# A change to a kernel

A Trainium2 kernel in Tile for eight cores. Each change is traced through the code before it is run; then its result is given, and at the end why.

## The inputs

From the reference program:

~~~python
kernel_name = 'mk_recurrent_d1_jaxref_r2_e43003'
_drawn_inputs = setup_float32
def setup_float32(seed: int=0):
    np.random.seed(seed)
    _w = jnp.asarray
    def _L0_attn_setup():
        import jax, jax.numpy as jnp
        import numpy as np
        B, C, L = (64, 256, 2048)
        key = jax.random.key(0)
        x = jax.random.normal(key, (B, C, L), dtype=jnp.float32)
        return {'x': x}
    _L0_attn_in = _L0_attn_setup()
    def _L0_ffn_setup():
        import jax, jax.numpy as jnp
        import numpy as np
        def sparsemax(z):
            E = z.shape[-1]
            z_sorted = -jnp.sort(-z, axis=-1)
            z_cum = jnp.cumsum(z_sorted, axis=-1)
            k = jnp.arange(1, E + 1, dtype=z.dtype)
            support = 1.0 + k * z_sorted > z_cum
            k_z = jnp.sum(support, axis=-1, keepdims=True)
            tau_sum = jnp.take_along_axis(z_cum, k_z.astype(jnp.int32) - 1, axis=-1)
            tau = (tau_sum - 1.0) / k_z.astype(z.dtype)
            return jnp.maximum(z - tau, 0.0)
        key = jax.random.key(0)
        ks = jax.random.split(key, 6)
        B, S, D_IN, D_OUT, E, R = (8, 1024, 2048, 2048, 8, 16)
        x = jax.random.normal(ks[0], (B, S, D_IN), dtype=jnp.float32)
        W_base = jax.random.normal(ks[1], (D_OUT, D_IN), dtype=jnp.float32) * D_IN ** (-0.5)
        b_base = jax.random.normal(ks[2], (D_OUT,), dtype=jnp.float32) * 0.01
        W_router = jax.random.normal(ks[3], (E, D_IN), dtype=jnp.float32) * D_IN ** (-0.5)
        b_router = jnp.zeros((E,), dtype=jnp.float32)
        lora_A = jax.random.normal(ks[4], (E, D_IN, R), dtype=jnp.float32) * D_IN ** (-0.5)
        lora_B = jnp.zeros((E, R, D_OUT), dtype=jnp.float32)
        return {'x': x, 'W_base': W_base, 'b_base': b_base, 'W_router': W_router, 'b_router': b_router, 'lora_A': lora_A, 'lora_B': lora_B}
    _L0_ffn_in = _L0_ffn_setup()
    _d = {'L0_attn_x': _L0_attn_in['x'], 'L0_ffn_W_base': _L0_ffn_in['W_base'], 'L0_ffn_b_base': _L0_ffn_in['b_base'], 'L0_ffn_W_router': _L0_ffn_in['W_router'], 'L0_ffn_b_router': _L0_ffn_in['b_router'], 'L0_ffn_lora_A': _L0_ffn_in['lora_A'], 'L0_ffn_lora_B': _L0_ffn_in['lora_B']}
    _x0 = _d['L0_attn_x']
    _d['L0_attn_x'] = jax.random.normal(jax.random.fold_in(jax.random.key(0), 1), (2, 2048, 2048), dtype=_x0.dtype)
    del _x0
    return _d
def setup_float32(seed=0):
    import zlib
    import numpy as np
    out = dict(_drawn_inputs(seed))
    spreads = {'L0_ffn_b_router': (0.0, 0.658), 'L0_ffn_lora_B': (0.0, 0.1)}
    factors = {'L0_ffn_b_base': 8.0}
    for name, (base, spread) in spreads.items():
        noise = np.random.default_rng([zlib.crc32(name.encode()), seed]).standard_normal(out[name].shape)
        drawn = base * np.exp(spread * noise) if base else spread * noise
        out[name] = jnp.asarray(drawn.astype(out[name].dtype))
    for name, factor in factors.items():
        out[name] = (out[name] * factor).astype(out[name].dtype)
    return out
def setup_inputs():
    return {k: jnp.asarray(v).astype(jnp.bfloat16) for k, v in setup_float32(0).items()}
~~~

## The kernel

This version passes the check below.

~~~python
from concourse import mybir, bass
from concourse.libnrt import PhysicalAddress, get_dma_mask_from_physical, logical_to_physical_core_id
BF = mybir.dt.bfloat16
F32 = mybir.dt.float32
I32 = mybir.dt.int32
ACT = mybir.ActivationFunctionType
ALU = mybir.AluOpType
AX = mybir.AxisListType
ET = mybir.EngineType
P = 128
D = 2048
KT = 16
NQ = 4
QW = 512
JW = 64
NT = 4
E = 8
R = 16
EPS = 1e-5
def input_shard_spec():
    return {"L0_attn_x": (None, ("core_a", "core_b", "hbm"), None)}
def kernel(tc, ins, outs):
    nc = tc.nc
    x_d = ins["L0_attn_x"]
    W_d = ins["L0_ffn_W_base"]
    b_d = ins["L0_ffn_b_base"]
    Wr_d = ins["L0_ffn_W_router"]
    br_d = ins["L0_ffn_b_router"]
    A_d = ins["L0_ffn_lora_A"]
    B_d = ins["L0_ffn_lora_B"]
    out = outs[0]
    out_v = out.rearrange("n (r ct p) (q c) -> n ct q p r c", r=8, ct=2, q=NQ)
    groups = [list(range(8))]
    class Pinned:
        def __init__(self, engine):
            self._engine = engine
        def __getattr__(self, name):
            call = getattr(self._engine, name)
            def issue(*args, **kwargs):
                return tc.keep_in_program_order(call(*args, **kwargs))
            return issue
    V, S, T, G, L = Pinned(nc.vector), Pinned(nc.scalar), Pinned(nc.tensor), Pinned(nc.gpsimd), Pinned(nc.sync)
    def last_on(engine):
        return next(i for i in reversed(nc.cur_bb.bb.instructions) if i.engine == engine)
    def gate(ins, dep):
        tc.add_manual_dep(
            ins.ins, dep.ins.name,
            mybir.DependencyInfo(mybir.DependencyClass.Sync, mybir.DependencyReason.DATA), reason="load order",
        )
    with (
        tc.sbuf_pool(name="const", bufs=1) as cp,
        tc.sbuf_pool(name="big", bufs=1) as big,
        tc.sbuf_pool(name="work", bufs=4) as wk,
        tc.sbuf_pool(name="small", bufs=1) as sm,
        tc.psum_pool(name="pt", bufs=2) as pt_pool,
        tc.psum_pool(name="ph", bufs=1) as ph_pool,
        tc.psum_pool(name="pg", bufs=1) as pg_pool,
        tc.psum_pool(name="pm", bufs=4) as pm_pool,
        tc.tile_pool(name="dram", bufs=1, space=bass.MemoryType.DRAM) as dp,
    ):
        idb = cp.tile([P, P], BF, name="idb")
        G.memset(idb[:], 1.0)
        G.affine_select(
            out=idb[:], in_=idb[:], pattern=[[-1, P]], base=0, channel_multiplier=1,
            compare_op=ALU.is_equal, fill=0.0,
        )
        idf = cp.tile([P, P], F32, name="idf")
        G.memset(idf[:], 1.0)
        G.affine_select(
            out=idf[:], in_=idf[:], pattern=[[-1, P]], base=0, channel_multiplier=1,
            compare_op=ALU.is_equal, fill=0.0,
        )
        nhalf = sm.tile([P, 1], F32, name="nhalf")
        G.memset(nhalf[:], -0.5)
        ones1 = sm.tile([P, 1], BF, name="ones1")
        V.memset(ones1[:], 1.0)
        smask = sm.tile([P, NT, E], F32, name="smask")
        V.memset(smask[:], 1.0)
        V.memset(smask[:, :, 0:1], 0.0)
        invk = sm.tile([P, NT, E], F32, name="invk")
        for e in range(E):
            V.memset(invk[:, :, e:e + 1], 1.0 / (e + 1))
        ones_r = sm.tile([1, P], BF, name="ones_r")
        V.memset(ones_r[:], 1.0)
        warm = sm.tile([P, 1], F32, name="warm")
        V.memset(warm[:], 0.0)
        epsq = sm.tile([P, 1], F32, name="epsq")
        V.memset(epsq[:], 0.25 * EPS)
        wz = sm.tile([P, QW], BF, name="wz")
        V.memset(wz[:], 0.0)
        pwarm = pg_pool.tile([P, QW], F32, name="pg")
        def spin(count):
            for _ in range(count):
                T.matmul(pwarm[:], wz[:, 0:P], wz[:], start=True, stop=True)
        sts = [sm.tile([P, 4, 6], F32, name=f"st{t}") for t in range(NT)]
        for t in (1, 2, 3):
            V.memset(sts[t][:, 3, 0:1], 512.0)
        ORDER = [0, 2, 1, 3]
        stage = big.tile([P, 2, D], BF, name="stage")
        land = big.tile([P, 3 * D], BF, name="land")
        w_nat = [stage[0:JW, 0, :], stage[0:JW, 1, :], land[0:JW, 2 * D:], land[JW:P, 2 * D:]]
        x_sb = [big.tile([P, D], BF, name=f"x{t}") for t in range(NT)]
        def load_x(q, t):
            n, ct = divmod(t, 2)
            return q.dma_start(out=x_sb[t][:], in_=x_d[n, ct * P:(ct + 1) * P, :])
        def load_w(eng, pid, q):
            return eng.dma_start(out=w_nat[q], in_=W_d[bass.ds(pid * JW + q * QW, JW), :])
        for h in range(2):
            L.dma_start(out=x_sb[0][:, h * 1024:(h + 1) * 1024], in_=x_d[0, 0:P, h * 1024:(h + 1) * 1024])
        apid = nc.scalar.partition_id()
        load_w(S, apid, 0)
        load_w(S, apid, 1)
        load_x(S, 2)
        S.activation(warm[:], warm[:], ACT.Abs_reciprocal_sqrt, bias=epsq[:], scale=0.25)
        pid = nc.sync.partition_id()
        a_nat = land[:, 0:D].rearrange("p (e k r) -> p e k r", e=E, k=KT)
        r_nat = sm.tile([P, E, KT], BF, name="r_nat")
        br_bc = sm.tile([P, E], BF, name="br_bc")
        wsend = [big.tile([P, KT, JW], BF, name=f"wsend{q}") for q in range(NQ)]
        wT = [big.tile([P, 8, KT, JW], BF, name=f"wT{q}") for q in range(NQ)]
        g_sb = sm.tile([P, 2 * KT], F32, name="g_sb")
        gall = sm.tile([P, 8, 2 * KT], F32, name="gall")
        NSB = 2
        rdr = [dp.tile([7, P, QW], BF, name=f"rdr{i}") for i in range(3)]
        rsb = [big.tile([P, 7, QW], BF, name=f"rsb{i}") for i in range(NSB)]
        xn = [big.tile([P, D], BF, name=f"xn{t}") for t in range(NT)]
        xT = big.tile([P, KT, NT * P], BF, name="xT")
        mvs = [sm.tile([P, 2], F32, name=f"mv{t}") for t in range(NT)]
        rst = [sm.tile([P, 1], F32, name=f"rst{t}") for t in range(NT)]
        sums = [sm.tile([P, 2], F32, name=f"sums{t}") for t in range(NT)]
        negm = [sm.tile([P, 1], F32, name=f"negm{t}") for t in range(NT)]
        def transposes(src):
            ps = [pt_pool.tile([P, 8, P], BF, name="pt") for half in range(2)]
            for half in range(2):
                for kk in range(8):
                    T.transpose(ps[half][:, kk, :], src[:, half * 8 + kk, :], idb[:])
            return ps
        def w_transpose(q, k0, k1, pool, name):
            ps = pool.tile([P, k1 - k0, JW], BF, name=name)
            src = w_nat[q].rearrange("p (d k) -> p k d", k=KT)
            for k in range(k0, k1):
                T.transpose(ps[:, k - k0, :], src[:, k, :], idb[0:JW, 0:JW])
            return ps
        def w_transpose23(half):
            src = land[:, 2 * D:].rearrange("p (d k) -> p k d", k=KT)
            ps = pt_pool.tile([P, 8, P], BF, name="pt")
            for kk in range(8):
                T.transpose(ps[:, kk, :], src[:, half * 8 + kk, :], idb[:])
            return ps
        def w_evac23(ps):
            for half in range(2):
                for q in (2, 3):
                    S.mul(wsend[q][:, half * 8:(half + 1) * 8, :], ps[half][:, :, (q - 2) * JW:(q - 1) * JW], 0.5)
        def w_evac(q, ps, base, cuts):
            for k0, k1 in zip(cuts, cuts[1:]):
                ev = S.mul(wsend[q][:, k0:k1, :], ps[:, k0 - base:k1 - base, :], 0.5)
            return ev
        def x_transpose(t):
            return transposes(xn[t][:].rearrange("p (d k) -> p k d", k=KT))
        def x_evac(t, ps, half, eng, k0=0, k1=8):
            dst = xT[:, half * 8 + k0:half * 8 + k1, t * P:(t + 1) * P]
            if eng is V:
                V.tensor_copy(out=dst, in_=ps[half][:, k0:k1, :])
            else:
                S.copy(out=dst, in_=ps[half][:, k0:k1, :])
        def bn(t, c):
            V.bn_stats(out=sts[t][:, c, :], in_=x_sb[t][:, c * 512:(c + 1) * 512])
        def bn_end(t, triples=8):
            V.bn_aggr(out=mvs[t][:], in_=sts[t][:].rearrange("p a b -> p (a b)")[:, 0:triples * 3])
            V.tensor_scalar(out=rst[t][:], in0=mvs[t][:, 1:2], scalar1=0.25, scalar2=0.25 * EPS, op0=ALU.mult, op1=ALU.add)
        def act_sum(t):
            S.activation(xn[t][:], x_sb[t][:], ACT.Copy, accum_out=sums[t][:, 0:1])
            S.mul(negm[t][:], sums[t][:, 0:1], -1.0 / D)
        def act_sq(t):
            S.activation(xn[t][:], x_sb[t][:], ACT.Square, bias=negm[t][:], accum_out=sums[t][:, 1:2])
        def act_end(t):
            V.tensor_scalar(out=mvs[t][:, 0:1], in0=negm[t][:], scalar1=-1.0, scalar2=None, op0=ALU.mult)
            V.tensor_scalar(out=rst[t][:], in0=sums[t][:, 1:2], scalar1=0.25 / D, scalar2=0.25 * EPS, op0=ALU.mult, op1=ALU.add)
        def rpow(t):
            G.tensor_tensor(out=rst[t][:], in0=rst[t][:], in1=nhalf[:], op=ALU.pow)
        def act_bn(t, c):
            cs = slice(c * 512, (c + 1) * 512)
            S.activation(xn[t][:, cs], x_sb[t][:, cs], ACT.Copy, scale=-1.0 / 512, accum_out=negm[t][:])
            S.activation(xn[t][:, cs], x_sb[t][:, cs], ACT.Square, bias=negm[t][:], accum_out=sts[t][:, c, 2:3])
            S.mul(sts[t][:, c, 1:2], negm[t][:], -1.0)
        def bn_end_act(t, triples=8):
            V.bn_aggr(out=mvs[t][:], in_=sts[t][:].rearrange("p a b -> p (a b)")[:, 0:triples * 3])
            S.activation(rst[t][:], mvs[t][:, 1:2], ACT.Abs_reciprocal_sqrt, bias=epsq[:], scale=0.25)
        def norm(t):
            for k in (slice(0, 8), slice(8, KT)):
                V.tensor_scalar(
                    out=xn[t][:].rearrange("p (d k) -> p d k", k=KT)[:, :, k], in0=x_sb[t][:].rearrange("p (d k) -> p d k", k=KT)[:, :, k],
                    scalar1=mvs[t][:, 0:1], scalar2=rst[t][:], op0=ALU.subtract, op1=ALU.mult,
                )
        h_sb = sm.tile([P, NT, E * R], F32, name="h_sb")
        z = sm.tile([P, NT, E], F32, name="z")
        zs = sm.tile([P, NT, E], F32, name="zs")
        zc = sm.tile([P, NT, E], F32, name="zc")
        tau = sm.tile([P, NT], F32, name="tau")
        wgt = sm.tile([P, NT, E], F32, name="wgt")
        hw = sm.tile([P, NT, E * R], BF, name="hw")
        hwT = cp.tile([P, NT, P], BF, name="hwT")
        acomb = cp.tile([P, KT, E * R + E], BF, name="acomb")
        def make_acomb():
            V.tensor_scalar(
                out=acomb[:, :, 0:E * R].rearrange("p k (e r) -> p k e r", e=E),
                in0=a_nat.rearrange("p e k r -> p k e r"), scalar1=0.5, scalar2=None, op0=ALU.mult,
            )
            V.tensor_scalar(
                out=acomb[:, :, E * R:], in0=r_nat[:].rearrange("p e k -> p k e"), scalar1=0.5, scalar2=None, op0=ALU.mult,
            )
        def lora_a(j):
            t = ORDER[j]
            ps = pg_pool.tile([P, E * R + E], F32, name="pg") if j == 1 else ph_pool.tile([P, E * R + E], F32, name="ph")
            for k in range(KT):
                T.matmul(ps[:], xT[:, k, t * P:(t + 1) * P], acomb[:, k, :], start=(k == 0), stop=(k == KT - 1))
            return ps
        def lora_evac(j, ps):
            V.tensor_copy(out=h_sb[:, j, :], in_=ps[:, 0:E * R])
            V.tensor_tensor(out=z[:, j, :], in0=ps[:, E * R:], in1=br_bc[:], op=ALU.add)
        def sparsemax(j0, j1):
            m = j1 - j0
            for j in range(j0, j1):
                V.max(out=zs[:, j, :], in_=z[:, j, :])
            sl = slice(j0, j1)
            V.tensor_tensor_scan(
                out=zc[:, sl].rearrange("p t e -> p (t e)"), data0=smask[:, sl].rearrange("p t e -> p (t e)"),
                data1=zs[:, sl].rearrange("p t e -> p (t e)"), initial=0.0, op0=ALU.mult, op1=ALU.add,
            )
            V.scalar_tensor_tensor(out=zc[:, sl], in0=zc[:, sl], scalar=-1.0, in1=invk[:, sl], op0=ALU.add, op1=ALU.mult)
            V.tensor_reduce(out=tau[:, sl], in_=zc[:, sl], axis=AX.X, op=ALU.max)
            V.tensor_tensor(out=wgt[:, sl], in0=z[:, sl], in1=tau[:, sl].unsqueeze(2).broadcast_to([P, m, E]), op=ALU.subtract)
            V.tensor_scalar(out=wgt[:, sl], in0=wgt[:, sl], scalar1=0.0, scalar2=None, op0=ALU.max)
            V.tensor_tensor(
                out=hw[:, sl].rearrange("p t (e r) -> p (t e) r", e=E),
                in0=h_sb[:, sl].rearrange("p t (e r) -> p (t e) r", e=E),
                in1=wgt[:, sl].rearrange("p t e -> p (t e)").unsqueeze(2).broadcast_to([P, m * E, R]),
                op=ALU.mult,
            )
        def hw_transpose(j0, j1):
            psh = pt_pool.tile([P, NT, P], BF, name="pt")
            for j in range(j0, j1):
                T.transpose(psh[:, j, :], hw[:, j, :], idb[:])
            V.tensor_copy(out=hwT[:, j0:j1], in_=psh[:, j0:j1, :])
        Dt = [big.tile([P, D], BF, name=f"D{ct}") for ct in range(2)]
        prods = {}
        def diff(ct):
            V.tensor_tensor(out=Dt[ct][:], in0=xn[2 + ct][:], in1=xn[ct][:], op=ALU.subtract)
        def prod(n, ct):
            prods[n, ct] = stage[:, n, :] if ct == 0 else land[:, n * D:(n + 1) * D]
            V.tensor_tensor(out=prods[n, ct], in0=xn[n * 2 + ct][:], in1=Dt[ct][:], op=ALU.mult)
        def main_w(ps, q, t, k0, k1, r0=0, r1=8, first=True):
            for k in range(k0, k1):
                T.matmul(
                    ps[:, r0 * JW:r1 * JW].rearrange("p (r j) -> p r j", r=r1 - r0), xT[:, k, t * P:(t + 1) * P],
                    wT[q][:, r0:r1, k, :], start=first and k == 0, stop=False,
                )
        def main_b(ps, q, t, r0=0, r1=8):
            T.matmul(
                ps[:, r0 * JW:r1 * JW], hwT[:, ORDER.index(t), :], B_sb[:, q * QW + r0 * JW:q * QW + r1 * JW],
                start=False, stop=True,
            )
        def pm():
            return pm_pool.tile([P, QW], F32, name="pm")
        def silu(ps, q, c0=0, c1=QW):
            f = wk.tile([P, QW], F32, name="f", bufs=3)
            V.tensor_tensor(out=f[:, c0:c1], in0=ps[:, c0:c1], in1=b_bc[:, q * QW + c0:q * QW + c1], op=ALU.add)
            g = wk.tile([P, QW], BF, name="g", bufs=6)
            S.activation(g[:, c0:c1], f[:, c0:c1], ACT.Silu)
            return g
        tsrc = [sm.tile([KT, 2], F32, name=f"tsrc{q}") for q in range(NQ)]
        tok = [sm.tile([KT, 8, 2], F32, name=f"tok{q}") for q in range(NQ)]
        qv = sm.tile([KT, 2, P], BF, name="qv")
        def q_bcast(q):
            qb = wk.tile([P, 2, QW], BF, name="qb", bufs=1)
            for n in range(2):
                ps = pt_pool.tile([P, QW], F32, name="pt")
                for kk in range(4):
                    T.matmul(ps[:, kk * P:(kk + 1) * P], idb[0:KT, q * 4 + kk:q * 4 + kk + 1].broadcast_to([KT, P]), qv[:, n, :], start=True, stop=True)
                S.copy(out=qb[:, n, :], in_=ps[:])
            return qb
        def make_s(q, t, qb):
            n, ct = divmod(t, 2)
            cs = slice(q * QW, (q + 1) * QW)
            pr = wk.tile([P, QW], BF, name="pr", bufs=2)
            V.tensor_tensor(out=pr[:], in0=qb[:, n, :], in1=Dt[ct][:, cs], op=ALU.mult)
            V.tensor_tensor(out=xn[t][:, cs], in0=xn[t][:, cs], in1=pr[:], op=ALU.add)
        def flat(q):
            return wT[q][:].rearrange("p r k j -> p (r k j)")
        def landing(i):
            q, j = divmod(i, NT)
            if q == 0:
                if j < 2:
                    return rsb[j], rsb[j][:]
                return rdr[j - 2], rdr[j - 2][:].rearrange("r p c -> p r c")
            half = j % 2
            if j < 2:
                return wT[q - 1], flat(q - 1)[:, half * 4096:half * 4096 + 7 * QW].rearrange("p (r c) -> p r c", r=7)
            if q == 3:
                return wT[0], flat(0)[:, half * 4096:half * 4096 + 7 * QW].rearrange("p (r c) -> p r c", r=7)
            if q == 2:
                return rsb[half], rsb[half][:]
            if half == 0:
                return land, land[:, 0:7 * QW].rearrange("p (r c) -> p r c", r=7)
            return rdr[2], rdr[2][:].rearrange("r p c -> p r c")
        def finish(cc, sem, q, t, g, c0=0, c1=QW, dest=None, local=None, late=()):
            n, ct = divmod(t, 2)
            o = wk.tile([P, QW], BF, name="o", bufs=4)
            oc, cs = slice(c0, c1), slice(q * QW + c0, q * QW + c1)
            V.tensor_tensor(out=o[:, oc], in0=g[:, oc], in1=xn[t][:, cs], op=ALU.mult)
            done = V.tensor_tensor(out=o[:, oc], in0=o[:, oc], in1=x_sb[t][:, cs], op=ALU.add)
            view = landing(q * NT + ORDER.index(t))[1][:, :, oc] if dest is None else dest
            cuts = {0: [1, 8], 1: [1, 7, 8], 2: [1, 3, 7, 8]}[len(late)]
            parts = list(zip(cuts, cuts[1:], [sem, *late]))
            for arm in tc.SwitchCoreId([ET.Pool, ET.SP], n=128):
                r = arm.logical % 8
                root = PhysicalAddress.from_phys(logical_to_physical_core_id(arm.logical - r, arm.node_id_4))
                if r:
                    mask = get_dma_mask_from_physical(arm.pa.phys, root.phys)
                    low, c = 0, 0
                    for bit in range(16):
                        if mask >> bit & 1 and c < 8:
                            low |= 1 << bit
                            c += 1
                    cc.remote_dma(view[:, r - 1, :], o[:, oc], remote_sem=next(s for lo, hi, s in parts if lo <= r < hi), pid=root.pnc, routing_id=root.rid, dma_engine_mask=low, local_sem=local)
                    if local is not None:
                        cc.wait_inc(local, 8, acquire_for_writing=[o[:, oc]])
                else:
                    nc.sync.dma_start(out=out_v[n, ct, q, :, 0, oc], in_=o[:, oc])
                    for lo, hi, part in parts:
                        cc.wait_inc(part, (hi - lo) * 8, acquire=[view[:, lo - 1:hi - 1, :]])
                        nc.sync.dma_start(out=out_v[n, ct, q, :, lo:hi, oc], in_=view[:, lo - 1:hi - 1, :])
            return done
        with tc.collective(
            replica_groups=groups,
            shared_outs=[b[:] for b in wT + rdr + rsb + tok + [gall, land]],
            sems=NQ + 6 + NQ + NQ * NT + 11,
        ) as cc:
            G_SEM, CREDIT, TILE = NQ + 5, NQ + 6, NQ + 6 + NQ
            def credit(q, release):
                for b in release:
                    V.memset(b, 0.0)
                V.memset(tsrc[q][:], 0.0)
                sem = cc.sems[CREDIT + q]
                with tc.issue_after(last_on(ET.Pool)):
                    inc = cc.remote_dma_broadcast_einops(tok[q][:], tsrc[q][:], remote_sem=sem, repeat="R p f -> S p R f")
                return sem, inc, tok[q]
            def take(c):
                cc.wait_inc(c[0], c[1], acquire=[c[2][:]], block_collective=True)
            def gather(dst, src, sem, buf):
                with tc.issue_after(last_on(ET.Pool)):
                    inc = cc.remote_dma_broadcast_einops(dst, src, remote_sem=sem, repeat="R p f -> S p R f")
                cc.wait_inc(sem, inc, acquire=[buf])
            def gather_w(q, k0=0, k1=KT, sem=None):
                dst = wT[q][:, :, k0:k1, :]
                gather(
                    dst.rearrange("p r k j -> p r (k j)"), wsend[q][:, k0:k1, :].rearrange("p k j -> p (k j)"),
                    cc.sems[q] if sem is None else sem, dst,
                )
            spin(7)
            wa = w_transpose(0, 0, 4, pt_pool, "pt")
            wb = w_transpose(0, 4, KT, pt_pool, "pt")
            w_evac(0, wa, 0, (0, 4))
            for c in range(4):
                bn(0, c)
            bn_end_act(0)
            w_ev = w_evac(0, wb, 4, (4, 8, KT))
            gather_w(0, 0, 4)
            for i, (k0, k1) in enumerate(((4, 8), (8, 12), (12, KT))):
                gather_w(0, k0, k1, cc.sems[NQ + i])
            b_bc = cp.tile([P, D], BF, name="b_bc")
            B_sb = cp.tile([P, D], BF, name="B_sb")
            gate(load_x(L, 1), w_ev)
            L.dma_start(out=a_nat, in_=A_d.rearrange("e (p k) r -> p e k r", p=P))
            L.dma_start(out=r_nat[:], in_=Wr_d.rearrange("e (p k) -> p e k", p=P))
            L.dma_start(out=br_bc[:], in_=br_d[:].unsqueeze(0).broadcast_to([P, E]))
            load_x(L, 3)
            load_w(L, pid, 2)
            load_w(L, pid, 3)
            L.dma_start(out=B_sb[:], in_=B_d.rearrange("e r o -> (e r) o"))
            L.dma_start(out=b_bc[:], in_=b_d[:].unsqueeze(0).broadcast_to([P, D]))
            w1 = w_transpose(1, 0, KT, ph_pool, "ph")
            spin(1)
            act_bn(2, 3)
            norm(0)
            x0 = x_transpose(0)
            spin(1)
            bn(2, 0)
            x_evac(0, x0, 0, V, 0, 4)
            x_evac(0, x0, 0, S, 4, 8)
            bn(2, 1)
            bn(2, 2)
            bn_end_act(2, 7)
            x_evac(0, x0, 1, S)
            norm(2)
            w_evac(1, w1, 0, (0, 8, KT))
            p00 = pm()
            main_w(p00, 0, 0, 0, 8)
            x2 = x_transpose(2)
            x_evac(2, x2, 0, V)
            x_evac(2, x2, 1, S)
            diff(0)
            prod(0, 0)
            main_w(p00, 0, 0, 8, KT)
            gather_w(1)
            act_bn(1, 3)
            for c in range(3):
                bn(1, c)
            bn_end_act(1, 7)
            S.activation(warm[:], warm[:], ACT.Silu)
            norm(1)
            make_acomb()
            p02 = pm()
            main_w(p02, 0, 2, 0, KT)
            act_bn(3, 3)
            bn(3, 0)
            x1 = x_transpose(1)
            x_evac(1, x1, 0, V)
            x_evac(1, x1, 1, S)
            l0 = lora_a(0)
            bn(3, 1)
            lora_evac(0, l0)
            bn(3, 2)
            bn_end(3, 7)
            rpow(3)
            prod(1, 0)
            wt0 = w_transpose23(0)
            lora_evac(1, lora_a(1))
            wt1 = w_transpose23(1)
            w_evac23([wt0, wt1])
            gather_w(2, 0, 12)
            norm(3)
            diff(1)
            lora_evac(2, lora_a(2))
            p01 = pm()
            main_w(p01, 0, 1, 0, 4)
            x3 = x_transpose(3)
            x_evac(3, x3, 0, S)
            x_evac(3, x3, 1, S)
            prod(0, 1)
            V.tensor_tensor(out=prods[0, 0], in0=prods[0, 0], in1=prods[0, 1], op=ALU.add)
            prod(1, 1)
            V.tensor_tensor(out=prods[1, 0], in0=prods[1, 0], in1=prods[1, 1], op=ALU.add)
            sparsemax(0, 3)
            psg = pg_pool.tile([P, 2, KT], F32, name="pg")
            def gram(n):
                for k in range(KT):
                    T.matmul(psg[:, n, k:k + 1], prods[n, 0][:, k * P:(k + 1) * P], ones1[:], start=True, stop=True)
            main_w(p01, 0, 1, 4, KT)
            gram(0)
            l3 = lora_a(3)
            p03 = pm()
            main_w(p03, 0, 3, 0, 2)
            gram(1)
            S.copy(out=g_sb[:], in_=psg[:].rearrange("p n k -> p (n k)"))
            gather(gall[:], g_sb[:], cc.sems[G_SEM], gall[:])
            gather_w(2, 12, KT, cc.sems[NQ + 3])
            gather_w(3)
            lora_evac(3, l3)
            main_w(p03, 0, 3, 2, 7)
            hw_transpose(0, 3)
            main_w(p03, 0, 3, 7, 9)
            gs = sm.tile([P, 2 * KT], F32, name="gs")
            V.tensor_reduce(out=gs[:], in_=gall[:].rearrange("p r f -> p f r"), axis=AX.X, op=ALU.add)
            psgt = pg_pool.tile([KT, 2, P], F32, name="pg")
            for n in range(2):
                T.transpose(psgt[:, n, :], gs[:, n * KT:(n + 1) * KT], idf[:])
            gt = sm.tile([KT, 2 * P], F32, name="gt")
            S.activation(gt[:], psgt[:].rearrange("k n f -> k (n f)"), ACT.Tanh, scale=0.125 / (D ** 0.5))
            sparsemax(3, 4)
            for n in range(2):
                V.tensor_scalar(
                    out=qv[:, n, :], in0=gt[:, n * P:(n + 1) * P], scalar1=0.25, scalar2=0.25 if n == 0 else -0.25,
                    op0=ALU.mult, op1=ALU.add,
                )
            q_dr = dp.tile([2, D], BF, name="q_dr")
            L.dma_start(out=q_dr[:].rearrange("n (k f) -> k n f", k=KT), in_=qv[:])
            L.dma_start(out=stage[:, 0:2, QW:], in_=q_dr[:, QW:].unsqueeze(0).broadcast_to([P, 2, D - QW]))
            main_b(p00, 0, 0)
            main_b(p02, 0, 2)
            main_b(p01, 0, 1)
            main_w(p03, 0, 3, 9, 12)
            hw_transpose(3, 4)
            qb = q_bcast(0)
            g00 = silu(p00, 0)
            main_w(p03, 0, 3, 12, KT)
            main_b(p03, 0, 3)
            g02 = silu(p02, 0)
            def put(j, t, g):
                make_s(0, t, qb)
                finish(cc, cc.sems[TILE + j], 0, t, g)
            put(0, 0, g00)
            g01 = silu(p01, 0)
            put(1, 2, g02)
            g03 = silu(p03, 0)
            c = credit(0, [])
            put(2, 1, g01)
            put(3, 3, g03)
            for q in range(1, NQ):
                qb = stage[:, 0:2, q * QW:(q + 1) * QW]
                take(c)
                for j, t in enumerate(ORDER):
                    sem = cc.sems[TILE + q * NT + j]
                    ps = pm()
                    if (q, j) == (NQ - 1, NT - 2):
                        take(c)
                    if q == NQ - 1 and j >= NT - 3:
                        extra = TILE + NQ * NT
                        for half in range(2):
                            i = (j - NT + 3) * 2 + half
                            c0, c1 = half * QW // 2, (half + 1) * QW // 2
                            if half:
                                ps = pm()
                            if i == 5:
                                T.matmul(ps[:, c0:c1], ones_r[:], b_bc[0:1, q * QW + c0:q * QW + c1], start=True, stop=False)
                            main_w(ps, q, t, 0, KT, half * 4, half * 4 + 4, first=i < 5)
                            main_b(ps, q, t, half * 4, half * 4 + 4)
                            if half == 0:
                                make_s(q, t, qb)
                            if i == 5:
                                g = wk.tile([P, QW], BF, name="g", bufs=6)
                                S.activation(g[:, c0:c1], ps[:, c0:c1], ACT.Silu)
                            else:
                                g = silu(ps, q, c0, c1)
                            flat_at = (flat(2)[:, 4096:], flat(2)[:, 6144:], flat(0), flat(0)[:, 4096:], land, flat(1))[i]
                            finish(
                                cc, cc.sems[extra + j - NT + 3] if half else sem, q, t, g, c0, c1,
                                flat_at[:, 0:7 * QW // 2].rearrange("p (r c) -> p r c", r=7), cc.sems[extra + 3 + i] if i < 5 else None,
                                {4: [cc.sems[extra + 8]], 5: [cc.sems[extra + 9], cc.sems[extra + 10]]}.get(i, []),
                            )
                        continue
                    main_w(ps, q, t, 0, KT)
                    main_b(ps, q, t)
                    make_s(q, t, qb)
                    g = silu(ps, q)
                    if j == NT - 1:
                        c = credit(q, [r[0:1, 0, 0:2] for r in rsb] if q == 1 else [])
                    finish(cc, sem, q, t, g)
                    if (q, j) == (NQ - 1, 0):
                        c = credit(q, [wT[0][0:1, 0, 0, 0:2], wT[0][0:1, 4, 0, 0:2], land[0:1, 0:2], wT[1][0:1, 0, 0, 0:2], wT[1][0:1, 4, 0, 0:2]])
~~~

## The check

Each version is built for the chip and then run in the instruction-level simulator with its race detector on. The run must end, and the outputs must be finite and agree with the reference within bounds. A version can fail by a data race, a semaphore race, a deadlock, NaN or inf, wrong values, a read of memory that it has not written, or a refusal by the build. The simulator fills memory that was never written with NaN and refuses most reads of bytes that still belong to an earlier tile. Tile gives a tile its slot at its first write; tiles of one tag take their slots in the order in which the code first writes them, while other ready work may be reordered; a deadlock over slots is found when the kernel is built. The race detector takes semaphore waits and drains, with what follows from them, as order. Queue order serves between TensorE's matmuls and transposes, except in the row-tile case below; on another engine it does not order a compute instruction's write after an earlier compute instruction's read, whatever the distance. It also counts as data races, when nothing orders them, two engines on one PSUM bank and 32-partition quadrant, reads included; two matmuls from different row tiles of one tiling mode into one bank and quadrant; and two Pool instructions in which different Q7 cores both read or both write the same 16 partitions, the cores being counted from each operand's start partition. A wait on an engine's compute instruction covers its earlier compute instructions. Most reads of SBUF or PSUM bytes last written under another tensor's name are refused, padding included.

## Change 1, to the kernel above

~~~diff
--- before.py
+++ after.py
@@ -303,6 +303,7 @@
             if half == 0:
                 return land, land[:, 0:7 * QW].rearrange("p (r c) -> p r c", r=7)
             return rdr[2], rdr[2][:].rearrange("r p c -> p r c")
+        sent = []
         def finish(cc, sem, q, t, g, c0=0, c1=QW, dest=None, local=None, late=()):
             n, ct = divmod(t, 2)
             o = wk.tile([P, QW], BF, name="o", bufs=4)
@@ -324,7 +325,10 @@
                             c += 1
                     cc.remote_dma(view[:, r - 1, :], o[:, oc], remote_sem=next(s for lo, hi, s in parts if lo <= r < hi), pid=root.pnc, routing_id=root.rid, dma_engine_mask=low, local_sem=local)
                     if local is not None:
-                        cc.wait_inc(local, 8, acquire_for_writing=[o[:, oc]])
+                        if o not in sent:
+                            sent.append(o)
+                        if len(late) == 1:
+                            cc.wait_inc(local, len(sent) * 8, acquire_for_writing=[b[:] for b in sent])
                 else:
                     nc.sync.dma_start(out=out_v[n, ct, q, :, 0, oc], in_=o[:, oc])
                     for lo, hi, part in parts:
@@ -334,9 +338,9 @@
         with tc.collective(
             replica_groups=groups,
             shared_outs=[b[:] for b in wT + rdr + rsb + tok + [gall, land]],
-            sems=NQ + 6 + NQ + NQ * NT + 11,
+            sems=NQ + 4 + NQ + 2 * NT + 7,
         ) as cc:
-            G_SEM, CREDIT, TILE = NQ + 5, NQ + 6, NQ + 6 + NQ
+            G_SEM, CREDIT, TILE = NQ + 3, NQ + 4, NQ + 4 + NQ
             def credit(q, release):
                 for b in release:
                     V.memset(b, 0.0)
@@ -428,7 +432,7 @@
             lora_evac(1, lora_a(1))
             wt1 = w_transpose23(1)
             w_evac23([wt0, wt1])
-            gather_w(2, 0, 12)
+            gather_w(2)
             norm(3)
             diff(1)
             lora_evac(2, lora_a(2))
@@ -454,7 +458,6 @@
             gram(1)
             S.copy(out=g_sb[:], in_=psg[:].rearrange("p n k -> p (n k)"))
             gather(gall[:], g_sb[:], cc.sems[G_SEM], gall[:])
-            gather_w(2, 12, KT, cc.sems[NQ + 3])
             gather_w(3)
             lora_evac(3, l3)
             main_w(p03, 0, 3, 2, 7)
@@ -462,6 +465,8 @@
             main_w(p03, 0, 3, 7, 9)
             gs = sm.tile([P, 2 * KT], F32, name="gs")
             V.tensor_reduce(out=gs[:], in_=gall[:].rearrange("p r f -> p f r"), axis=AX.X, op=ALU.add)
+            main_b(p00, 0, 0)
+            main_b(p02, 0, 2)
             psgt = pg_pool.tile([KT, 2, P], F32, name="pg")
             for n in range(2):
                 T.transpose(psgt[:, n, :], gs[:, n * KT:(n + 1) * KT], idf[:])
@@ -476,8 +481,6 @@
             q_dr = dp.tile([2, D], BF, name="q_dr")
             L.dma_start(out=q_dr[:].rearrange("n (k f) -> k n f", k=KT), in_=qv[:])
             L.dma_start(out=stage[:, 0:2, QW:], in_=q_dr[:, QW:].unsqueeze(0).broadcast_to([P, 2, D - QW]))
-            main_b(p00, 0, 0)
-            main_b(p02, 0, 2)
             main_b(p01, 0, 1)
             main_w(p03, 0, 3, 9, 12)
             hw_transpose(3, 4)
@@ -500,12 +503,12 @@
                 qb = stage[:, 0:2, q * QW:(q + 1) * QW]
                 take(c)
                 for j, t in enumerate(ORDER):
-                    sem = cc.sems[TILE + q * NT + j]
+                    sem = cc.sems[TILE + q % 2 * NT + j]
                     ps = pm()
                     if (q, j) == (NQ - 1, NT - 2):
                         take(c)
                     if q == NQ - 1 and j >= NT - 3:
-                        extra = TILE + NQ * NT
+                        extra = TILE + 2 * NT
                         for half in range(2):
                             i = (j - NT + 3) * 2 + half
                             c0, c1 = half * QW // 2, (half + 1) * QW // 2
@@ -525,8 +528,8 @@
                             flat_at = (flat(2)[:, 4096:], flat(2)[:, 6144:], flat(0), flat(0)[:, 4096:], land, flat(1))[i]
                             finish(
                                 cc, cc.sems[extra + j - NT + 3] if half else sem, q, t, g, c0, c1,
-                                flat_at[:, 0:7 * QW // 2].rearrange("p (r c) -> p r c", r=7), cc.sems[extra + 3 + i] if i < 5 else None,
-                                {4: [cc.sems[extra + 8]], 5: [cc.sems[extra + 9], cc.sems[extra + 10]]}.get(i, []),
+                                flat_at[:, 0:7 * QW // 2].rearrange("p (r c) -> p r c", r=7), cc.sems[extra + 3] if i < 5 else None,
+                                {4: [cc.sems[extra + 4]], 5: [cc.sems[extra + 5], cc.sems[extra + 6]]}.get(i, []),
                             )
                         continue
                     main_w(ps, q, t, 0, KT)
~~~

### Trace

1. Hunks in order.
 - `sent = []`, shared by all `finish` calls.
 - In `finish`, the per-call wait on `local` becomes one wait, issued only when `len(late) == 1`, over every tile in `sent` (tag `o`).
 - Semaphores: fewer allocated; `G_SEM`, `CREDIT`, `TILE` shift.
 - `gather_w(2, 0, 12)` becomes `gather_w(2)`; the later `gather_w(2, 12, KT, ...)` goes (`wsend[2]`, `wT[2]`).
 - `main_b(p00)` and `main_b(p02)` move up, ahead of the `psgt` transposes (two `pm` banks, `hwT`, `B_sb`).
 - Tile semaphores become `TILE + q % 2 * NT + j`; `extra = TILE + 2 * NT`.
 - The five local semaphores collapse to `extra + 3`; the late ones move to `extra + 4..6`.

2. Semaphore indices. NQ = 4, NT = 4: the allocation is 4 + 4 + 4 + 8 + 7 = 27, so 0..26. `gather_w` uses 0..3 whole and 4, 5, 6 for the split parts of q = 0. `G_SEM` = 7, `CREDIT` = 8..11, `TILE` = 12..19, `extra` = 20. Second halves use 20..22, the local one 23, the late ones 24, 25, 26. Index 7 formerly served the second part of `gather_w(2)`, which is removed, so `G_SEM` does not collide. All are in range and distinct apart from the intended sharing.

3. Does the whole `gather_w(2)` have its source? `w_evac23([wt0, wt1])` stands just before it and writes both halves, k 0..7 and 8..15, of `wsend[2]` and `wsend[3]`. With k0 = 0 and k1 = 16 the destination is all of `wT[2]`, and the single wait in `gather` acquires `dst`, the same range. The bytes are all written and acquired.

4. Do the moved `main_b` calls have operands? They read `hwT[:, 0, :]` and `hwT[:, 1, :]`, because `ORDER.index(0)` = 0 and `ORDER.index(2)` = 1. `hw_transpose(0, 3)` fills entries 0..2 earlier in the code. `B_sb` was loaded on the sync queue long before. Both accumulate with `start=False` on groups already carried through k = 15 in `p00` and `p02`. The Trainium skill's PSUM page says a matmul without `first_mm` adds where the written bit is set, and those full-width groups set it on all 512 columns. The neighbouring `psgt` is in the `pg` pool, another bank. Nothing is lost.

5. Tile semaphores, first trips. For q = 0 the `put` calls use 12..15; q = 1 uses 16..19; q = 2 uses 12..15 again; q = 3 uses 16..19 again. Each root wait expects 7 × 8 = 56 from one use, apart from the split finishes with late semaphores. Can a q = 2 increment arrive before the root has finished the q = 0 wait? Senders at q = 2 first `take` credit 1, whose release list holds only `rsb`, the landings of q = 0, j = 0 and 1. Those memsets follow the root's output reads of the two tiles, so 12 and 13 are covered. For j = 2 and 3 (`rdr[0]`, `rdr[1]`) no release names the buffer, so cover depends on which queue carries the root's `wait_inc`. The printed lines do not show that. This stays a possible semaphore race, not a certain one.

6. Local semaphore count. Do the arms inflate `len(sent)`? `o` is created once per `finish` call, before the loop over arms, and `if o not in sent` appends it once. Calls i = 0..4 pass `local`; i = 5 passes None. At i = 4 `late` has one entry, and every non-root arm there sees five tiles: 5 × 8 = 40. Five remote DMAs of 8 increments each give 40 per sender. The value is right, and only one wait uses the semaphore, so the sum cannot be met early.

7. Now the tiles that the wait names. `o = wk.tile([P, QW], BF, name="o", bufs=4)`: every call takes a fresh tile from one tag with four slots. In the last quarter the sequence is q = 3, j = 0 (one tile), then i = 0, 1, 2, 3, 4, 5. Before the change, each of i = 0..4 ended with `cc.wait_inc(local, 8, acquire_for_writing=[o[:, oc]])`, so the last access of tile i came inside call i, and its slot could be released before tile i + 4 was written.

8. After the change, calls i = 0, 1, 2, 3 have `late` of length 0 and issue no wait. The one wait is in call i = 4: `cc.wait_inc(local, len(sent) * 8, acquire_for_writing=[b[:] for b in sent])`, naming tiles 0, 1, 2, 3 and 4. That wait is therefore an accessor of tile 0, and a tile's slot is freed only after all its accessors.

9. By hand over the four slots. Tile 0 takes a slot at its first write, `V.tensor_tensor(out=o[:, oc], in0=g...)`. Tiles 1, 2 and 3 take the other three once older tiles, q = 3, j = 0 included, are released. All four slots now belong to tiles 0..3, and none can be released before the call-4 wait. Tile 4's first write needs a fifth slot.

10. Can the wait go first? It needs semaphore 23 at 40. Tiles 0..3 supply 32; the last 8 come from call 4's `remote_dma`, whose source is tile 4 after its two Vector writes. The wait also names tile 4 itself. So the write of tile 4 waits for tile 0's release, that release waits for the `wait_inc`, and the `wait_inc` waits for tile 4's write. Might reordering help? Tiles of one tag get their first writes in code order, and every edge of this cycle is a dependency. Nothing breaks it. The shorter path for the root core (r = 0) does not matter either: the arms are all in the one program that is scheduled.

11. Other tags in that stretch: `g` has 6 slots, `f` 3 and `pr` 2, and their last readers are unchanged. Tile 5 of `o` would be stuck in the same way behind tile 4.

12. Weighing. The q % 2 reuse leaves a possible semaphore race, but it would show only during a run. The slot cycle over `o` exists on every schedule: five tiles must be live at once where four slots exist. The scheduler meets it while the kernel is being built, before any simulation. The forecast is a deadlock over slots, at the first write of the `o` tile for i = 4.

Verdict before the run: it deadlocks (chance of passing: 3 in 100).

### Result

The version deadlocked.

~~~text
concourse.bass_interp.DeadlockException: Deadlock detected!
Tile o_3874 (needed by I-3875, InstTensorTensor from kernel.py::40) is waiting for a slot of tag 'o' (without tag= or offset=, a tile's tag is its name) of pool 'work' (bufs=4); all of that tag's slots are held by o_3123, o_3309, o_3499, o_3685.
If the tiles on a line above must be live at the same time, raise bufs= for their tag or give some of them another tag.
Core 0, ins I-3876, InstTensorTensor from kernel.py::40 deadlocked waiting for instruction I-3875, InstTensorTensor from kernel.py::40 to complete in instruction I-3876
Core 0, ins I-3877, BassTileSwitchBlock from kernel.py::316 deadlocked waiting for instruction I-3876, InstTensorTensor from kernel.py::40 to complete in instruction I-3877
Core 0, ins I-4204, InstTensorTensor from kernel.py::40 deadlocked waiting for instruction I-3876, InstTensorTensor from kernel.py::40 to start in instruction I-4204
Core 0, ins I-4206, BassTileSwitchBlock from kernel.py::316 deadlocked waiting for instruction I-4205, InstTensorTensor from kernel.py::40 to complete in instruction I-4206
Core 0, ins I-4206, BassTileSwitchBlock from kernel.py::316 deadlocked waiting for instruction I-4056, InstRemoteWaitInc from kernel.py::335 to start in instruction I-4206
Core 0, ins I-4206, BassTileSwitchBlock from kernel.py::316 deadlocked waiting for instruction I-3968, InstRemoteWaitInc from kernel.py::331 to start in instruction I-4206
Core 0, ins I-4206, BassTileSwitchBlock from concourse/ke
~~~

## Trying a fix

Steps 8 to 10 found it: o_3874, needed by I-3875, is the i = 4 tile; o_3123, o_3309, o_3499 and o_3685 are i = 0..3. A repair must wait for those four first. Step 5's sharing at q = 2, j = 2 and 3 also lacks cover.

~~~diff
--- before.py
+++ after.py
@@ -328,6 +328,7 @@
                         if o not in sent:
                             sent.append(o)
-                        if len(late) == 1:
-                            cc.wait_inc(local, len(sent) * 8, acquire_for_writing=[b[:] for b in sent])
+                        batch = sent if len(sent) == 4 else sent[4:]
+                        if batch:
+                            cc.wait_inc(local, len(batch) * 8, acquire_for_writing=[b[:] for b in batch])
                 else:
                     nc.sync.dma_start(out=out_v[n, ct, q, :, 0, oc], in_=o[:, oc])
@@ -339,5 +340,5 @@
             replica_groups=groups,
             shared_outs=[b[:] for b in wT + rdr + rsb + tok + [gall, land]],
-            sems=NQ + 4 + NQ + 2 * NT + 7,
+            sems=NQ + 4 + NQ + 2 * NT + 9,
         ) as cc:
             G_SEM, CREDIT, TILE = NQ + 3, NQ + 4, NQ + 4 + NQ
@@ -504,5 +505,5 @@
                 take(c)
                 for j, t in enumerate(ORDER):
-                    sem = cc.sems[TILE + q % 2 * NT + j]
+                    sem = cc.sems[TILE + (2 * NT + 5 + j if q == 2 and j > 1 else q % 2 * NT + j)]
                     ps = pm()
                     if (q, j) == (NQ - 1, NT - 2):
~~~

Call i = 3 declares 32 for four tiles; tile i = 4 reuses one of their slots, so its 8 increments follow that wait, and its own wait reaches 40. Semaphores 27 and 28 serve q = 2, j = 2 and 3, making 29. Elsewhere the credits, read with the in-order sync waits and the reuse of o, cover the sharing. The risk is that the detector sees less of that order, or that split waits on one local semaphore are counted otherwise. Chance of passing: 66 in 100.

The patched version passed the check.

The run confirms that the patched version builds and passes the check; it was not run on a chip. The patch cures the slot cycle and gives up the single wait and two of the saved semaphores: 29 against 41 originally and 27 in the change. "A repair must wait for those four first" is false: a fifth slot, if it fits, would also break the cycle. The semaphores added at q = 2 were not tested alone, so "lacks cover" is not proven.

## Why change 1 failed

A slot is released only after all accessors of its tile. A wait that names several tiles is an accessor of each, so neither it nor the switch block it stands in may depend on the first write that needs one of their slots. The rule comes from Tile's slot handling and the build's message. Before the change, in calls i = 0..4, each non-root arm's own `cc.wait_inc(local, 8, ...)` was its last access to that call's tile, so that slot could be released before a later call.

On a chip. The build stops while the instructions are being ordered, so no program exists and nothing reaches a chip.

The trace in hindsight. The forecast was right, and steps 8 to 10 decided it.

Step 5 is false in "which queue carries the root's `wait_inc`": by default it executes nothing, so no queue carries it; later accesses of the acquired buffers wait. Step 10's "It needs semaphore 23 at 40" is false for the same reason: the declaration needs no count. What blocks is its place as accessor inside call 4's switch block. The cycle stands. Step 2's "0..3 whole" is false for index 0, which serves only k 0..3 of q = 0; its count of indices is right.

Step 5's doubt about reusing semaphores 14 and 15 is not settled: the first build stopped before any run, and the patched version gives those two uses semaphores 27 and 28. Step 5 did not trace q = 3, whose reuse of 16 to 19 begins after `credit(2, [])`. The patched version keeps that reuse, and that of 12 and 13, and passed.

To carry over. When several per-tile completion waits are merged into one later wait, count the tiles of that tag which the merged wait keeps live, the one it must still write included, against `bufs`.
